# Spatial-reduction softmax attention followed by multi-scale ReLU linear attention on feature maps

A Trainium2 kernel in Tile, and a series of changes to it. Each change is traced through the code, then its result is given.

`first_pass` runs the softmax attention, produces the query, key and value planes and expanded convolution weights in DRAM scratch, and sums its denominators into `seen` to test them against bounds. `second_pass` loads `planes` and `wtd`, lets `paired` build differences of neighbouring cells on VectorE and copy the odd columns on GpSimd, and lets `convolve` multiply them on TensorE into three PSUM banks per call. ScalarE and VectorE combine those banks into `kt` and `vts`, which `summed` multiplies into key-value sums and `replicated` spreads and stores in `repd`. `third_pass` applies these sums to the queries and projects the result. Pools with tagged slots hold all tiles, and the dependencies between tiles order the engines.

## The inputs

The reference program's inputs, by name, type and shape:

~~~text
x: float32 [8, 256, 64, 64]
L0_conv_w_q: float32 [256, 256]
L0_conv_w_kv: float32 [512, 256]
L0_conv_w_sr: float32 [256, 256, 4, 4]
L0_conv_norm_g: float32 [256]
L0_conv_norm_b: float32 [256]
L0_conv_w_out: float32 [256, 256]
L0_conv_gamma_s: float32 [1]
L1_conv_w_qkv: float32 [768, 256]
L1_conv_w_dw: float32 [768, 1, 5, 5]
L1_conv_w_pw: float32 [96, 8, 8]
L1_conv_w_proj: float32 [256, 512]
L1_conv_bn_gamma: float32 [256]
L1_conv_bn_beta: float32 [256]
L1_conv_bn_mean: float32 [256]
L1_conv_bn_var: float32 [256]
~~~

## The kernel

This version passes the check below. Parts that the changes do not touch are left out, as marked.

~~~python
from contextlib import ExitStack
from types import SimpleNamespace
import concourse.bass as bass
import concourse.tile as tile
from concourse import mybir
from concourse._compat import with_exitstack
from concourse.masks import make_identity
F32 = mybir.dt.float32
AF = mybir.ActivationFunctionType
ALU = mybir.AluOpType
AX = mybir.AxisListType
P = 128
C = 256
HH = WW = 64
HW = HH * WW
R = 4
NB = HH // R
NK = NB * NB
HEADS = 8
D0 = C // HEADS
D1 = 8
NH = P // D1
KS = 5
QB = 512
NG = HW // QB
LN_EPS = 1e-6
BN_EPS = 1e-6
ATT_EPS = 1e-15
E_BUFS = 12
SUM_MAX = 1e17
INVERSE_MAX = 1e25
PW = WW + KS - 1
RS = 16
NS = HH // RS
BR = QB // WW
PE_TAPS = 6
# ... lines 37 to 53 left out
):
    nc = tc.nc
    B = x.shape[0]
    const = ctx.enter_context(tc.tile_pool(name="g_const", bufs=1))
    xpool = ctx.enter_context(tc.tile_pool(name="g_xpool", bufs=2))
    one = ctx.enter_context(tc.tile_pool(name="g_one", bufs=1))
    two = ctx.enter_context(tc.tile_pool(name="g_two", bufs=2))
    psum = ctx.enter_context(tc.tile_pool(name="g_psum", bufs=1, space=bass.MemoryType.PSUM))
    def bank(name):
        return psum.tile([P, 512], F32, tag="mm", name=name, bufs=4)
    def load_x(b):
        xt = xpool.tile([P, 2, HW], F32, tag="x", name=f"x_g")
        src = x[b].rearrange("(c p) n -> p c n", p=P)
        for i in range(4):
            n = HW // 4
            nc.sync.dma_start(xt[:, :, i * n : (i + 1) * n], src[:, :, i * n : (i + 1) * n])
        return xt
    def load(src, name):
        t = const.tile(list(src.shape), F32, tag=name, name=name)
        nc.sync.dma_start(t, src)
        return t
    wsr = const.tile([P, 2, R * R, C], F32, tag="wsr", name="wsr")
# ... lines 76 to 87 left out
    ident = const.tile([P, P], F32, tag="ident", name="ident")
    make_identity(nc, ident)
    mean_w = const.tile([P, P], F32, tag="mean_w", name="mean_w")
    nc.vector.memset(mean_w, 1.0 / C)
    mhalf = const.tile([P, 2], F32, tag="mhalf", name="mhalf")
    nc.vector.memset(mhalf, -0.5)
    wbd = const.tile([P, 6, P], F32, tag="wbd", name="wbd")
# ... lines 95 to 103 left out
    wtap = const.tile([P, 2, PE_TAPS, P], F32, tag="wtap", name="wtap")
# ... lines 105 to 107 left out
    bn = const.tile([P, 3, 2], F32, tag="bn", name="bn")
# ... lines 109 to 114 left out
    def steps(todo):
        for _ in todo:
            pass
    def keys_values(b, xt, kk, vv):
        taps_x = xt.rearrange("p c (i r j s) -> p c i r j s", r=R, s=R, j=WW // R)
        xr = two.tile([P, 2, NK], F32, tag="e", name=f"xr_g", bufs=4)
# ... lines 121 to 142 left out
        sq = two.tile([P, 2, NK], F32, tag="e", name=f"sq_g", bufs=4)
# ... lines 144 to 156 left out
        rstd = two.tile([P, 2, 2], F32, tag="rstd", name=f"rstd_g")
        nc.vector.tensor_scalar_add(rstd[:, 0], var[:, 0:2], LN_EPS)
        nc.gpsimd.tensor_tensor(rstd[:, 1], rstd[:, 0], mhalf, ALU.pow)
        wide = two.tile([P, 2, P], F32, tag="e", name=f"wide_g", bufs=4)
# ... lines 161 to 163 left out
        for kc in range(2):
            nc.tensor.matmul(rs[:, kc * P : (kc + 1) * P], wide[:, kc], ident, start=True, stop=True)
        yield
        for ci in range(2):
# ... lines 168 to 188 left out
    def layer0(b, xt):
        kk = one.tile([P, 2, NK], F32, tag="kk", name=f"kk_g")
        vv = one.tile([P, 2, C], F32, tag="vv", name=f"vv_g")
        yield from keys_values(b, xt, kk, vv)
        def queries(g, c):
# ... lines 194 to 202 left out
            qs = two.tile([P, QB], F32, tag="q", name=f"q_g_{g}_{c}")
            nc.scalar.mul(qs, ps, D0**-0.5)
            return qs
        def scores(w):
            g, c, h, bp = w["at"]
            rows = slice(h * D0, (h + 1) * D0)
            u = f"g_{g}_{c}_{h}_{bp}"
            sc = psum.tile([P, 2, NK], F32, tag="sc", name=f"sc_{u}", bufs=2)
            for j in range(2):
                blk = 2 * bp + j
                nc.tensor.matmul(
                    sc[:, j], w["q"][rows, blk * P : (blk + 1) * P], kk[rows, c], start=True, stop=True
                )
            nmax = two.tile([P, 2], F32, tag="nmax", name=f"nmax_{u}")
            nc.vector.tensor_reduce(nmax, sc, AX.X, ALU.max, negate=True)
            w["e"] = two.tile([P, 2, NK], F32, tag="e", name=f"e_{u}", bufs=4)
            for j in range(2):
# ... lines 220 to 226 left out
        def turned(w):
            u = "_".join(map(str, w["at"]))
            pt = bank(f"et_g_{u}").rearrange("p (k j n) -> p k j n", k=2, j=2)
            for kc in range(2):
                for j in range(2):
                    nc.tensor.transpose(pt[:, kc, j], w["e"][:, j, kc * P : (kc + 1) * P], ident)
            w["et"] = two.tile([P, 2, 2, P], F32, tag="et", name=f"et_g_{u}", bufs=3)
            nc.scalar.copy(w["et"], pt)
        def valued(w):
            g, c, h, bp = w["at"]
            if h == bp == 0:
                w["group"]["av"] = psum.tile([P, 4, 4, D0], F32, tag="av", name=f"av_g_{g}_{c}")
# ... lines 239 to 248 left out
        def normed(w):
            u = f"g_{w['at'][0]}_{w['at'][1]}"
            rsum = two.tile([P, 4, 4], F32, tag="rsum", name=f"rsum_{u}")
            nc.vector.reciprocal(rsum, w["sums"])
            tok = two.tile([P, 4, 4, D0], F32, tag="tok", name=f"tok_{u}", bufs=3)
            nc.vector.tensor_tensor(
                tok, w["group"]["av"], rsum.unsqueeze(3).to_broadcast([P, 4, 4, D0]), ALU.mult
            )
            return tok
        def rows_again(g, c, tok):
            pt = bank(f"a_g_{g}_{c}")
            for blk in range(4):
                nc.tensor.transpose(
                    pt[:, blk * P : (blk + 1) * P], tok[:, blk].rearrange("p h d -> p (h d)"), ident
                )
            a = two.tile([P, QB], F32, tag="att", name=f"att_g_{g}_{c}")
            nc.scalar.copy(a, pt)
            return a
        def added(g, att):
            cols = slice(g * QB, (g + 1) * QB)
            for oc in range(2):
                ps = bank(f"o_g_{g}_{oc}")
                for c in range(2):
                    nc.tensor.matmul(
                        ps, wout[:, c, oc * P : (oc + 1) * P], att[c], start=(c == 0), stop=(c == 1)
                    )
                nc.vector.scalar_tensor_tensor(
                    xt[:, oc, cols], ps, gam[:, 0:1], xt[:, oc, cols], ALU.mult, ALU.add
                )
# ... lines 278 to 280 left out
        for n in range(len(order) + 6):
            if n < len(order):
                g, c, h, bp = order[n]
                if n % per == 0:
                    u = f"g_{g}_{c}"
                    sums = two.tile([P, 4, 4], F32, tag="sums", name=f"sums_{u}")
                    group = {}
                work[n] = {"at": order[n], "q": q[n // per], "sums": sums, "group": group}
                scores(work[n])
                if n % per == per - 3 and n + per < len(order):
                    q[n // per + 1] = queries(*order[n + per][:2])
            if 0 <= n - 1 < len(order):
                turned(work[n - 1])
            if 0 <= n - 2 < len(order):
                valued(work[n - 2])
                if (n - 2) % per == per - 1:
                    toks[(n - 2) // per] = normed(work[n - 2])
            if n >= 4 and (n - 4) % per == per - 1:
                i = (n - 4) // per
                att[i] = rows_again(i // 2, i % 2, toks.pop(i))
            if n >= 5 and (n - 5) % (2 * per) == 2 * per - 1:
                i = (n - 5) // (2 * per)
                added(i, [att.pop(2 * i), att.pop(2 * i + 1)])
            work.pop(n - 3, None)
            yield
    def qkv_strip(b, xt, chunk, s, made):
        u = f"g_{chunk}_{s}"
        st = two.tile([P, RS + 4, PW], F32, tag="strip", name=f"strip_{u}", bufs=4)
# ... lines 309 to 313 left out
        if s == NS - 1:
            nc.gpsimd.memset(st[:, RS + 2 :, 2 : PW - 2], 0.0)
        lo, hi = max(s * RS - 2, 0), min((s + 1) * RS + 2, HH)
        n_pieces = -(-(hi - lo) // BR)
        cuts = [lo + (hi - lo) * i // n_pieces for i in range(n_pieces + 1)]
        for r0, r1 in zip(cuts, cuts[1:]):
            ps = bank(f"qkv_{u}_{r0}")[:, : (r1 - r0) * WW]
            for ci in range(2):
# ... lines 322 to 327 left out
                )
            at = r0 - s * RS + 2
            nc.scalar.copy(
                st[:, at : at + r1 - r0, 2 : PW - 2], ps.rearrange("p (r w) -> p r w", w=WW)
            )
            yield
    def tap_view(st, tap, row, rows):
        dy, dx = tap // KS, tap % KS
        return st[:, row + dy : row + dy + rows, dx : dx + WW]
    def depthwise(st, dw, chunk, which):
        for i, tap in enumerate(which):
            src, w = tap_view(st, tap, 0, RS), wdw[:, chunk, tap : tap + 1]
            if i == 0:
                nc.vector.tensor_scalar_mul(dw, src, w)
            else:
                nc.vector.scalar_tensor_tensor(dw, src, w, dw, ALU.mult, ALU.add)
            yield
    def inside(name, st, func):
        flat = two.tile([P, RS * WW], F32, tag="flat", name=name)
        nc.scalar.activation(
            flat.rearrange("p (r w) -> p r w", w=WW), st[:, 2 : RS + 2, 2 : PW - 2], func
        )
        return flat
    def kv_sums(b, t, s, strips, dws, sums, kvm):
        if s == 0:
            sums[t] = psum.tile([P, 2, C], F32, tag="kv", name=f"kv_g_{t}")
# ... lines 354 to 357 left out
        for i in range(n_tiles):
            u = f"g_{t}_{s}_{i}"
            pt = bank(f"kvt_{u}").rearrange("p (s k d) -> p s k d", s=2, k=2)
            for j in range(2):
                nc.tensor.transpose(pt[:, 0, j], flats[j][:, i * P : (i + 1) * P], ident)
                nc.tensor.matmul(
                    pt[:, 1, j],
                    dws[j].rearrange("p r w -> p (r w)")[:, i * P : (i + 1) * P],
                    wbd[:, 2 + 2 * j + t],
                    start=True,
                    stop=True,
                )
            kt = two.tile([P, 2, P], F32, tag="kt", name=f"kt_{u}")
            nc.scalar.activation(kt, pt[:, :, 0], AF.Relu)
            vt = two.tile([P, 2, P + 1], F32, tag="vt", name=f"vt_{u}")
# ... lines 373 to 375 left out
            for src in range(2):
                nc.tensor.matmul(
                    kv[:, src, : P + 1],
                    kt[:, src],
                    vt[:, src],
                    start=(s == 0 and i == 0 and src == 0),
                    stop=(s == NS - 1 and i == n_tiles - 1),
                    skip_group_check=True,
                )
        if s == NS - 1:
            for src in range(2):
                m = one.tile([P, P + NH], F32, tag=f"kvm{t}{src}", name=f"kvm_g_{t}_{src}")
# ... lines 388 to 391 left out
    def apply(b, s, xt, strips, dws, kvm):
        qs = {}
        for t in range(2):
            qs[t, 0] = inside(f"q0_g_{s}_{t}", strips[t], AF.Relu)
            qs[t, 1] = dws[t].rearrange("p r w -> p (r w)")
            for k in range(RS // BR):
                ps = bank(f"qa_g_{s}_{t}_{k}")
                cols = slice(k * QB, (k + 1) * QB)
                nc.tensor.matmul(ps, wbd[:, t], qs[t, 1][:, cols], start=True, stop=(PE_TAPS == 0))
                for i, tap in enumerate(pe_taps):
                    nc.tensor.matmul(
                        ps.rearrange("p (r w) -> p r w", w=WW),
                        wtap[:, t, i],
                        tap_view(strips[t], tap, k * BR, BR),
                        start=False,
                        stop=(i == PE_TAPS - 1),
                    )
                nc.scalar.activation(qs[t, 1][:, cols], ps, AF.Relu)
                yield
        for k in range(RS // BR):
            u = f"g_{s}_{k}"
            att = one.tile([P, 4, QB], F32, tag="att1", name=f"att1_{u}")
            tok = None
            for i in range(QB // P + 1):
                last, tok = tok, None
                if i < QB // P:
                    tok = two.tile([P, 2, 2, P], F32, tag="tok", name=f"tok1_{u}_{i}", bufs=3)
                    den = two.tile([P, 2, 2, 2, NH], F32, tag="den", name=f"den_{u}_{i}")
                    rows = slice(k * QB + i * P, k * QB + (i + 1) * P)
                    pns = []
                    for t in range(2):
                        pn = bank(f"n_{u}_{i}_{t}").rearrange("p (s n) -> p s n", s=2)
                        for src in range(2):
                            nc.tensor.matmul(
                                pn[:, src, : P + NH], qs[t, src][:, rows], kvm[t, src], start=True, stop=True
                            )
                        nc.vector.tensor_scalar_add(den[:, 0, t], pn[:, :, P : P + NH], ATT_EPS)
# ... lines 429 to 445 left out
            for oc in range(2):
# ... lines 447 to 451 left out
                y = two.tile([P, QB], F32, tag="y", name=f"y_{u}_{oc}")
# ... lines 453 to 458 left out
    def layer1(b, xt):
# ... lines 460 to 464 left out
        for n, (chunk, s, which) in enumerate(jobs):
            st = ready.pop()
            dw = two.tile([P, RS, WW], F32, tag="dw", name=f"dw_g_{chunk}_{s}", bufs=4)
            ahead = qkv_strip(b, xt, *jobs[n + 1][:2], ready) if n + 1 < len(jobs) else iter(())
            due = 0.0
            for i, _ in enumerate(depthwise(st, dw, chunk, which)):
                due += pace
                while due >= 1.0:
                    next(use, None)
                    due -= 1.0
                if i >= len(which) // 2 and i % 3 == 0:
                    next(ahead, None)
                yield
            steps(ahead)
            pair.append((st, dw))
            if len(pair) == 2:
# ... lines 481 to 483 left out
                if chunk >= 2:
                    use, pace = kv_sums(b, chunk % 2, s, strips, dws, sums, kvm), 0.5
                else:
                    use, pace = apply(b, s, xt, strips, dws, kvm), 0.5
            elif chunk >= 2:
# ... lines 489 to 496 left out
def phase(dy, dx):
    return dy // 2 * 8 + dx // 2 * 4 + dy % 2 * 2 + dx % 2
@with_exitstack
def first_pass(ctx: ExitStack, tc: tile.TileContext, a, fine, planes, x2d, kvd, wtd):
    nc = tc.nc
    B = a.x.shape[0]
    const = ctx.enter_context(tc.tile_pool(name="const", bufs=1))
    xpool = ctx.enter_context(tc.tile_pool(name="xpool", bufs=2))
    two = ctx.enter_context(tc.tile_pool(name="two", bufs=2))
    psum = ctx.enter_context(tc.tile_pool(name="psum", bufs=1, space=bass.MemoryType.PSUM))
    def bank(name):
        return psum.tile([P, 512], F32, tag="mm", name=name, bufs=5)
    def load(src, name):
        t = const.tile(list(src.shape), F32, tag=name, name=name)
        nc.sync.dma_start(t, src)
        return t
    x_tiles = {}
    def load_x(b):
        x_tiles[b] = xpool.tile([P, 2, HW], F32, tag="x", name=f"x_{b}")
        src = a.xp[b].rearrange("(c p) n -> p c n", p=P)
        for s in range(NG):
            cols = slice(s * QB, (s + 1) * QB)
            nc.sync.dma_start(x_tiles[b][:, :, cols], src[:, :, cols])
# ... lines 520 to 528 left out
    ident = const.tile([P, P], F32, tag="ident", name="ident")
    make_identity(nc, ident)
    mean_w = const.tile([P, P], F32, tag="mean_w", name="mean_w")
    nc.vector.memset(mean_w, 1.0 / C)
    ones_w = const.tile([P, D0], F32, tag="ones_w", name="ones_w")
    nc.vector.memset(ones_w, 1.0)
    mhalf = const.tile([P, 2], F32, tag="mhalf", name="mhalf")
    nc.vector.memset(mhalf, -0.5)
    seen = const.tile([P, 4 * B * NG], F32, tag="seen", name="seen")
    vt = const.tile([P, 4, 2, 4, D0 + 1], F32, tag="vt", name="vt")
    nc.gpsimd.memset(vt[:, :, :, :, D0:], 1.0)
    kva = const.tile([P, 2, D0 + 1], F32, tag="kva", name="kva")
    def conv_weights():
        for j in (2, 4, 3, 5, 0, 1):
            n = 6 if j >= 2 else 4
            wd = two.tile([P, 16, 6, 16], F32, tag="wd", name=f"wd_{j}", bufs=1)
            nc.sync.dma_start(wd[:, :, :4], a.w_big[:, j].rearrange("p g (n f) -> p g n f", n=4))
            if n == 6:
                nc.vector.tensor_add(wd[:, :, 4:], wd[:, :, 0:4:2], wd[:, :, 1:4:2])
            for i in range(8):
                w = two.tile([P, 2, 6 * 16, D1], F32, tag="wb", name=f"wb_{j}_{i}", bufs=1)
# ... lines 550 to 559 left out
    def keys_values(b):
        xt = x_tiles[b]
        ln = lambda name: two.tile([P, 2, NK], F32, tag="ln", name=f"{name}_{b}", bufs=3)
        xr = ln("xr")
        ps = psum.tile([P, QB], F32, tag="sr", name=f"sr_{b}").rearrange("p (o k) -> p o k", o=2)
        taps = sorted((phase(dy, dx), dy * R + dx) for dy in range(R) for dx in range(R))
        for f, tap in taps:
            w = two.tile([P, 2, C], F32, tag="wsr", name=f"wsr_{b}_{f}", bufs=4)
            nc.sync.dma_start(w, a.w_sr[:, :, tap])
            for ci in range(2):
                for oc in range(2):
                    nc.tensor.matmul(
# ... lines 572 to 574 left out
                        start=(f == ci == oc == 0),
                        stop=(f == R * R - 1 and ci == 1),
                        skip_group_check=True,
                    )
            yield
# ... lines 580 to 599 left out
        rstd = two.tile([P, 2, 2], F32, tag="rstd", name=f"rstd_{b}")
# ... lines 601 to 606 left out
        for kc in range(2):
            nc.tensor.matmul(rs[:, kc * P : (kc + 1) * P], wide[:, kc, :P], ident, start=True, stop=True)
        for ci in range(2):
            nc.vector.tensor_mul(xr[:, ci], xr[:, ci], rs)
# ... lines 611 to 614 left out
        kk = two.tile([P, 2, NK], F32, tag="kk", name=f"kk_{b}")
        vv = two.tile([P, 2, C], F32, tag="vv", name=f"vv_{b}")
# ... lines 617 to 633 left out
    def queries(b, s, c):
# ... lines 635 to 643 left out
        qs = two.tile([P, QB], F32, tag="q", name=f"q_{b}_{s}_{c}")
        nc.scalar.copy(qs, ps)
        return qs
    def scores(b, s, c, kc, qs):
        scs = [bank(f"sc_{b}_{s}_{c}_{kc}_{h}") for h in range(4)]
        for h in range(4):
            rows = slice(h * D0, (h + 1) * D0)
            nc.tensor.matmul(
                scs[h], kks[b][rows, c, kc * P : (kc + 1) * P], qs[rows], start=True, stop=True
            )
        es = []
        for h in range(4):
            e = two.tile([P, QB], F32, tag="e", name=f"e_{b}_{s}_{c}_{kc}_{h}", bufs=E_BUFS)
# ... lines 657 to 660 left out
    def valued(b, s, c, kc, es):
        if kc == 0:
            sums["av"] = psum.tile([P, QB], F32, tag="av", name=f"av_{b}_{s}_{c}")
        for h in range(4):
            cols = slice(h * D0, (h + 1) * D0)
            nc.tensor.matmul(
                sums["av"][cols],
                vvs[b][:, kc, c * P + h * D0 : c * P + (h + 1) * D0],
                es[h],
                start=(kc == 0),
                stop=(kc == 1),
            )
    def joined(es0, es1):
        for h in range(4):
            nc.gpsimd.tensor_tensor(es0[h], es0[h], es1[h], ALU.add)
    def counted(b, s, c, es):
        sums["den"] = psum.tile([P, QB], F32, tag="den", name=f"den_{b}_{s}_{c}")
        for h in range(4):
            nc.tensor.matmul(sums["den"][h * D0 : (h + 1) * D0], ones_w, es[h], start=True, stop=True)
    def normed(b, s, c):
        av, den = sums["av"], sums["den"]
        i = 2 * ((b * NG + s) * 2 + c)
        att = two.tile([P, QB], F32, tag="att", name=f"att_{b}_{s}_{c}", bufs=4)
        r = two.tile([P, QB], F32, tag="rden", name=f"rden_{b}_{s}_{c}")
        nc.scalar.copy(att, av)
        nc.vector.reciprocal(r, den)
        nc.vector.tensor_mul(att, att, r)
        nc.scalar.activation(den, den, AF.Copy, accum_out=seen[:, i : i + 1])
        nc.scalar.activation(den, r, AF.Copy, accum_out=seen[:, i + 1 : i + 2])
        return att
    def added(b, s, att, oc):
        xt, cols = x_tiles[b], slice(s * QB, (s + 1) * QB)
        ps = bank(f"o_{b}_{s}_{oc}")
        for c in range(2):
            nc.tensor.matmul(ps, wout[:, c, oc * P : (oc + 1) * P], att[c], start=(c == 0), stop=(c == 1))
        nc.vector.scalar_tensor_tensor(
            xt[:, oc, cols], ps, gam[:, 0:1], xt[:, oc, cols], ALU.mult, ALU.add
        )
        nc.sync.dma_start(x2d[b][oc * P : (oc + 1) * P, cols], xt[:, oc, cols])
    def new_stage(b, s):
        st = two.tile([P, 6, 2, NB + 1, NB + 1], F32, tag="stage", name=f"stage_{b}_{s}")
        row, col = (0 if s // 4 else NB), (0 if s // 2 % 2 else NB)
        v = st.rearrange("p j f y x -> p (j f) y x")
        nc.gpsimd.memset(v[:, :, row], 0.0)
        nc.gpsimd.memset(v[:, :, :, col], 0.0)
        return st
    def interior(st, s):
        y, x = s // 4, s // 2 % 2
        return st[:, :, :, y : y + NB, x : x + NB]
    def qkv(b, s, st, j):
# ... lines 711 to 722 left out
        else:
            if j == 2:
                flats[b, s] = two.tile([P, 4, QB], F32, tag="flat", name=f"flat_{b}_{s}", bufs=1)
            flat = flats[b, s][:, j - 2]
            if j % 2:
                nc.vector.tensor_copy(flat, ps)
            else:
                nc.scalar.copy(flat, ps)
            nc.vector.tensor_copy(dst, flat.rearrange("p (f y x) -> p f y x", f=2, y=NB))
# ... lines 732 to 737 left out
    def turned(b, s, i):
        pt = bank(f"kvt_{b}_{s}_{i}").rearrange("p (j d) -> p j d", j=4)
        for j in range(4):
            nc.tensor.transpose(pt[:, j], flats[b, s][:, j, i * P : (i + 1) * P], ident)
        if i == 0:
            kts[b, s] = two.tile([P, 4, 2, P], F32, tag="kt", name=f"kt_{b}_{s}", bufs=1)
        nc.scalar.activation(kts[b, s][:, i], pt[:, 0:2], AF.Relu)
        nc.vector.tensor_copy(vt[:, i, :, :, :D0], pt[:, 2:4].rearrange("p t (j d) -> p t j d", j=4))
    def summed(b, s):
        kt = kts.pop((b, s))
        kv = bank(f"kv_{b}_{s}")[:, : 2 * (D0 + 1)].rearrange("p (t e) -> p t e", t=2)
        for i in range(4):
            for t in range(2):
                for j in range(4):
                    cols = slice(j * D0, (j + 1) * D0)
                    nc.tensor.matmul(
# ... lines 754 to 757 left out
                        stop=(i == 3),
                        skip_group_check=True,
                    )
        if s == 0:
            nc.vector.tensor_copy(kva, kv)
        else:
            nc.vector.tensor_add(kva, kva, kv)
        if s == NG - 1:
            m = two.tile([P, 2, P + NH], F32, tag="kvm", name=f"kvm_{b}", bufs=1)
# ... lines 767 to 776 left out
        def make_out(oc):
            return lambda: added(b, s, [att[b, s, 0], att[b, s, 1]], oc)
        def make_qkv(j):
            def go():
                if j == 2:
                    stages[b, s] = new_stage(b, s)
                qkv(b, s, stages[b, s], j)
            return go
        def make_turned(i):
            return lambda: turned(b, s, i)
# ... lines 787 to 794 left out
    for n in range(n_all + 7):
# ... lines 796 to 799 left out
        if 0 <= m < n_all:
            valued(*order[m], es[m])
            if order[m][3] == 1:
                counted(*order[m][:3], es.pop(m - 1))
                es.pop(m)
                att[order[m][:3]] = normed(*order[m][:3])
        if n < n_all and kc == 1:
            joined(es[n - 1], es[n])
        if n >= 10 and (n - 10) % 4 == 0:
            summed((n - 10) // 4 // NG, (n - 10) // 4 % NG)
        if n < n_all and kc == 0 and n + 2 < n_all:
            q.pop(n // 2 - 1, None)
            q[n // 2 + 1] = queries(*order[n + 2][:3])
        if n >= 6 and (n - 6) % 4 == 0 and (n - 6) // 4 < B * NG:
            fill += after((n - 6) // 4 // NG, (n - 6) // 4 % NG)
        next(weights, None)
        if n < n_all:
            b, at = n // 32, n % 32
            if b + 1 < B:
                if at == 10 and b > 0:
                    load_x(b + 1)
                if at == 12:
                    ahead = keys_values(b + 1)
                if 12 <= at < 20:
                    next(ahead)
                    next(ahead)
                elif at >= 20:
                    next(ahead, None)
        if fill:
# ... lines 829 to 832 left out
    both = const.tile([P, 2], F32, tag="both", name="both")
    nc.vector.tensor_reduce(both, seen.rearrange("p (n k) -> p k n", k=2), AX.X, ALU.add)
    total = bank("total")[:, :2]
    nc.tensor.matmul(total, mean_w, both, start=True, stop=True)
    fits = const.tile([P, 4], F32, tag="fits", name="fits")
    nc.vector.tensor_scalar(fits[:, 0:1], total[:, 0:1], SUM_MAX / C, None, ALU.is_le)
# ... lines 839 to 841 left out
def spread_sums(nc, m, msk, kva):
    for t in range(m.shape[1]):
        nc.vector.tensor_tensor(
            m[:, t, :P].rearrange("p (j e) -> p j e", e=D0),
            msk.rearrange("p (j e) -> p j e", e=D0),
            kva[:, t : t + 1, :D0].to_broadcast([P, 4, D0]),
            ALU.mult,
        )
        nc.vector.tensor_scalar_mul(m[:, t, P:], msk[:, ::D1], kva[:, t, D0:])
@with_exitstack
def second_pass(ctx: ExitStack, tc: tile.TileContext, a, planes, wtd, repd):
    nc = tc.nc
    B = a.x.shape[0]
    const = ctx.enter_context(tc.tile_pool(name="const2", bufs=1))
    two = ctx.enter_context(tc.tile_pool(name="two2", bufs=2))
    psum = ctx.enter_context(tc.tile_pool(name="psum2", bufs=1, space=bass.MemoryType.PSUM))
    def bank(name):
        return psum.tile([P, 512], F32, tag="mm", name=name, bufs=7)
    units = [(t, k, b) for t in range(2) for k in range(4) for b in range(B)]
    wt, data, cells = {}, {}, {}
    def load_weights(u, src):
        t, k, b = units[u]
        w = two.tile([P, 4, 6 * P], F32, tag="w", name=f"w_{t}_{k}_{src}", bufs=4)
        nc.sync.dma_start(w, wtd[2 + 2 * src + t][:, 4 * k : 4 * k + 4])
        wt[t, k, src] = w
    def load_data(u, src):
        t, k, b = units[u]
        d = two.tile([P, 4, (NB + 1) ** 2], F32, tag="d", name=f"d_{u}_{src}", bufs=6)
        nc.sync.dma_start(d, planes[b, 2 + 2 * src + t][4 * k : 4 * k + 4].rearrange("g p e -> p g e"))
        data[u, src] = d.rearrange("p g (y x) -> p g y x", x=NB + 1)
    def paired(u, src):
        d = data.pop((u, src))
        c = two.tile([P, 3, 4, (NB + 1) * NB // 2], F32, tag="c", name=f"c_{u}_{src}", bufs=3)
        v = c.rearrange("p n g (y x) -> p n g y x", x=NB // 2)
        d0, d1, d2 = (d[:, :, :, i : i + NB - 1 : 2] for i in range(3))
        nc.vector.tensor_sub(v[:, 0], d0, d1)
        nc.vector.tensor_sub(v[:, 1], d2, d1)
        nc.gpsimd.tensor_copy(v[:, 2], d1)
        cells[u, src] = c
    for src in range(2):
        load_weights(0, src)
        load_data(0, src)
    msk = const.tile([P, D0], F32, tag="msk", name="msk")
    nc.sync.dma_start(msk, a.mask4)
    rep_w = const.tile([P, P], F32, tag="rep_w", name="rep_w")
    nc.sync.dma_start(rep_w, a.replicate)
    vts = []
    for i in range(2):
        vts.append(const.tile([P, 2, 16, D0 + 1], F32, tag=f"vt{i}", name=f"vt{i}"))
        nc.gpsimd.memset(vts[i][:, :, :, D0:], 1.0)
    load_data(1, 0)
    load_data(1, 1)
    made, state = {}, {}
    def convolve(u, src):
        t, k, b = units[u]
        c, w = cells.pop((u, src)), wt[t, k, src]
        ps = [bank(f"cv_{u}_{src}_{i}") for i in range(3)]
        for g in range(4):
            for i in range(3):
                for da in range(2):
                    n = 2 * da + i if i < 2 else 4 + da
                    nc.tensor.matmul(
                        ps[i][:, g * P : (g + 1) * P],
                        c[:, i, g, da * (NB // 2) : da * (NB // 2) + P],
                        w[:, g, n * P : (n + 1) * P],
                        start=(da == 0),
                        stop=(da == 1),
                    )
        both = two.tile([P, QB], F32, tag="both", name=f"both_{u}_{src}")
        nc.scalar.copy(both, ps[2])
        if src == 0:
            made[u] = (two.tile([P, 2, 16, D0], F32, tag="kt", name=f"kt_{u}"), vts[u % 2])
        split = lambda ap: ap.rearrange("p (g f o) -> p g f o", g=4, f=16)
        for i in range(2):
            dst = made[u][src][:, i, :, :D0].rearrange("p f (g o) -> p g f o", g=4)
            if src == 0:
                s = two.tile([P, QB], F32, tag="s", name=f"s_{u}_{i}", bufs=3)
                nc.vector.tensor_add(s, ps[i], both)
                nc.scalar.activation(dst, split(s), AF.Relu)
            else:
                nc.vector.tensor_add(dst, split(ps[i]), split(both))
    def summed(u):
        kt, vt = made.pop(u)
        kv = psum.tile([P, QB], F32, tag="kv", name=f"kv_{u}")[:, : D0 + 1]
        for i in range(32):
            cols = slice(i % 4 * D0, (i % 4 + 1) * D0)
            nc.tensor.matmul(
                kv[cols], kt[:, i // 16, i % 16], vt[:, i // 16, i % 16], start=(i < 4), stop=(i >= 28)
            )
        m = two.tile([P, D0 + 4], F32, tag="m", name=f"m_{u}")
        nc.vector.tensor_mul(m[:, :D0], msk, kv[:, :D0])
        nc.vector.tensor_scalar_mul(m[:, D0:], msk[:, ::D1], kv[:, D0:])
        state["m"] = (u, m)
    def replicated():
        u, m = state.pop("m")
        t, k, b = units[u]
        ps = bank(f"rep_{u}")[:, : D0 + 4]
        nc.tensor.matmul(ps, rep_w, m, start=True, stop=True)
        r = two.tile([P, D0 + 4], F32, tag="rep", name=f"rep_{u}")
        nc.scalar.copy(r, ps)
        nc.sync.dma_start(repd[b, t][k], r)
    paired(0, 0)
    paired(0, 1)
    for u in range(len(units)):
        for src in range(2):
# ... lines 947 to 949 left out
            if u + 1 < len(units):
                paired(u + 1, src)
            if units[u][2] == 4 and u + 8 < len(units):
                load_weights(u + 4, src)
            if u > 0:
                if src == 0:
                    summed(u - 1)
                else:
                    replicated()
    summed(len(units) - 1)
    replicated()
@with_exitstack
def third_pass(ctx: ExitStack, tc: tile.TileContext, a, planes, x2d, kvd, wtd, repd, out):
    nc = tc.nc
    B = a.x.shape[0]
    const = ctx.enter_context(tc.tile_pool(name="const3", bufs=1))
    two = ctx.enter_context(tc.tile_pool(name="two3", bufs=2))
    psum = ctx.enter_context(tc.tile_pool(name="psum3", bufs=1, space=bass.MemoryType.PSUM))
    def bank(name):
        return psum.tile([P, 512], F32, tag="mm", name=name, bufs=8)
    wt, data, reps, kvms = {}, {}, {}, {}
    units = [(b, half) for b in range(B) for half in range(2)]
    def load_data(u, i):
        b, half = units[u]
        t, k = i // 4, i % 4
        d = two.tile([P, 4, 9 * (NB + 1)], F32, tag="d", name=f"d_{b}_{half}_{t}_{k}", bufs=5)
        at = 8 * (NB + 1) * half
        nc.sync.dma_start(
            d, planes[b, t][4 * k : 4 * k + 4, :, at : at + 9 * (NB + 1)].rearrange("g p e -> p g e")
        )
        data[u, i] = d.rearrange("p g (y x) -> p g y x", x=NB + 1)
    def load_sums(b):
        kvms[b] = two.tile([P, 2, P + NH], F32, tag="kvm", name=f"kvm_{b}")
        nc.sync.dma_start(kvms[b], kvd[b])
        reps[b] = two.tile([P, 2, 4, D0 + 4], F32, tag="reps", name=f"reps_{b}")
        for t in range(2):
            nc.sync.dma_start(reps[b][:, t], repd[b, t].rearrange("k p n -> p k n"))
    for i in range(8):
        if i < 4:
            load_data(0, i)
        w = const.tile([P, 4, 512], F32, tag=f"w{i}", name=f"w{i}")
        nc.sync.dma_start(w, wtd[i // 4][:, 4 * (i % 4) : 4 * (i % 4) + 4])
        wt[i] = w
        if i == 0:
            load_sums(0)
            pix = const.tile([P, 16], F32, tag="pix", name="pix")
            nc.sync.dma_start(pix, a.pixel)
    vec = const.tile([P, 6, 2], F32, tag="vec", name="vec")
    nc.sync.dma_start(vec, a.vecs)
    wproj = const.tile([P, 4, C], F32, tag="wproj", name="wproj")
    nc.sync.dma_start(wproj, a.w_proj)
    ident = const.tile([P, P], F32, tag="ident", name="ident")
    make_identity(nc, ident)
    mhalf = const.tile([P, 2], F32, tag="mhalf", name="mhalf")
    nc.vector.memset(mhalf, -0.5)
    bn = const.tile([P, 3, 2], F32, tag="bn", name="bn")
# ... lines 1006 to 1012 left out
    def scaled(u):
        b, half = units[u]
        tok = two.tile([P, 16, 2, P], F32, tag="tok", name=f"tok_{b}_{half}")
        toks[u] = tok
        def convolved(i):
# ... lines 1018 to 1020 left out
            for g in range(4):
                for n in range(4):
                    da, db = n // 2, n % 2
                    nc.tensor.matmul(
                        ps[:, g * P : (g + 1) * P].rearrange("p (y x) -> p y x", x=NB),
                        wt[i][:, g, n * P : (n + 1) * P],
                        d[:, g, da : da + 8, db : db + NB],
                        start=(n == 0),
                        stop=(n == 3),
# ... lines 1030 to 1032 left out
            q = two.tile([P, 4, P], F32, tag="qg", name=f"qg_{b}_{half}_{i}", bufs=3)
            nc.scalar.activation(q, ps.rearrange("p (g n) -> p g n", g=4), AF.Relu)
            bd = two.tile([P, 4, P + 16], F32, tag="bd", name=f"bd_{b}_{half}_{i}", bufs=3)
# ... lines 1036 to 1052 left out
        def applied(i, q, bd):
            t, k = i // 4, i % 4
            den = two.tile([P, 2, 4, 16], F32, tag="deng", name=f"deng_{b}_{half}_{i}")
            pns = []
            for j in range(2):
                pn = bank(f"ng_{b}_{half}_{i}_{j}").rearrange("p (h n) -> p h n", h=2)
                for h in range(2):
                    nc.tensor.matmul(
                        pn[:, h, : P + 16], q[:, 2 * j + h], bd[:, 2 * j + h], start=True, stop=True
                    )
                nc.vector.tensor_scalar_add(den[:, 0, 2 * j : 2 * j + 2], pn[:, :, P : P + 16], ATT_EPS)
# ... lines 1064 to 1074 left out
        for i in range(8):
# ... lines 1076 to 1078 left out
            elif u + 1 < len(units):
                load_data(u + 1, i - 4)
            if last is not None:
                applied(i - 1, *last)
            last = now
# ... lines 1084 to 1086 left out
    def projected(u):
        b, half = units[u]
        kvm, tok = kvms[b], toks[u]
        at = 8 * (NB + 1) * half
        dst = out[b].rearrange("(c p) n -> p c n", p=P)
        y = two.tile([P, 2, HW // 2], F32, tag="y", name=f"y_{b}_{half}", bufs=1)
        yv = y.rearrange("p c (y a i x b j) -> p c a b i j y x", y=8, a=2, i=2, x=NB, b=2, j=2)
        def loads(cls):
            raw = two.tile([P, 2, 4, 8 * (NB + 1)], F32, tag="raw", name=f"raw_{b}_{half}_{cls}")
            lo = (NB + 1) * (cls // 2) + at
            for t in range(2):
                nc.sync.dma_start(
                    raw[:, t],
                    planes[b, t].rearrange("g (k i f) e -> g k i f e", k=4, i=D1)[
                        :, cls, :, :, lo : lo + 8 * (NB + 1)
                    ],
                )
            xs = two.tile([P, 2, 4, P], F32, tag="xs", name=f"xs_{b}_{half}_{cls}")
# ... lines 1105 to 1112 left out
        def flat(cls, raw):
            q = two.tile([P, 2, 4, P], F32, tag="q", name=f"q_{b}_{half}_{cls}")
            col = cls % 2
            src = raw.rearrange("p t f (y x) -> p t f y x", x=NB + 1)
            for t in range(2):
                nc.scalar.activation(
                    q[:, t].rearrange("p f (y x) -> p f y x", x=NB),
                    src[:, t, :, :, col : col + NB],
                    AF.Relu,
                )
            return q
        def applied(cls, f, q):
            u = f"{b}_{half}_{cls}_{f}"
            den = two.tile([P, 2, 2, NH], F32, tag="den", name=f"den_{u}")
            pn = bank(f"n_{u}").rearrange("p (t n) -> p t n", t=2)
            for t in range(2):
                nc.tensor.matmul(pn[:, t, : P + NH], q[:, t, f], kvm[:, t], start=True, stop=True)
            nc.vector.tensor_scalar_add(den[:, 0], pn[:, :, P : P + NH], ATT_EPS)
            nc.vector.reciprocal(den[:, 1], den[:, 0])
            tr = two.tile([P, 2, P], F32, tag="tokr", name=f"tokr_{u}", bufs=3)
# ... lines 1133 to 1139 left out
        def turned(cls, f, tr, att):
            pa = bank(f"at_{b}_{half}_{cls}_{f}").rearrange("p (c n) -> p c n", c=4)
            for t in range(2):
                nc.tensor.transpose(pa[:, t], tr[:, t], ident)
                nc.tensor.transpose(pa[:, 2 + t], tok[:, 4 * cls + f, t], ident)
            nc.scalar.copy(att[:, :, f], pa)
        def proj(cls, att, xs, oc):
# ... lines 1147 to 1156 left out
            z = two.tile([P, 4, P], F32, tag="z", name=f"z_{u}")
# ... lines 1158 to 1177 left out
        for cls in range(4):
            att = two.tile([P, 4, 4, P], F32, tag="att", name=f"att_{b}_{half}_{cls}")
            for f in range(4):
                tr = applied(cls, f, flats[cls])
                yield
                if jobs:
                    jobs.pop(0)()
                    yield
                if last is not None:
                    turned(*last)
                    yield
                last = (cls, f, tr, att)
                if f == 0 and cls > 0:
                    p, xs = cls - 1, got.pop(cls - 1)[1]
                    jobs = [lambda p=p, xs=xs, att=was, oc=oc: proj(p, att, xs, oc) for oc in range(2)]
                if f == 1 and cls < 3:
                    got[cls + 1] = loads(cls + 1)
                if f == 2 and cls < 3:
                    flats[cls + 1] = flat(cls + 1, got[cls + 1][0])
            was = att
# ... lines 1198 to 1222 left out
def kernel_body(ctx: ExitStack, tc: tile.TileContext, a, out):
    nc = tc.nc
    B = a.x.shape[0]
    flag = ctx.enter_context(tc.tile_pool(name="flag", bufs=1))
    fine = flag.tile([P, 1], mybir.dt.int32, tag="fine", name="fine")
    dram = ctx.enter_context(tc.tile_pool(name="dram", bufs=1, space=bass.MemoryType.DRAM))
    def scratch(name, shape):
        return dram.tile(shape, F32, tag=name, name=name)
# ... lines 1231 to 1233 left out
    repd = {(b, t): scratch(f"rep_{b}_{t}", [4, P, D0 + 4]) for b in range(B) for t in range(2)}
    wtd = [scratch(f"wt_{j}", [P, 16, (4 if j < 2 else 6) * P]) for j in range(6)]
    first_pass(tc, a, fine, planes, x2d, kvd, wtd)
    second_pass(tc, a, planes, wtd, repd)
# ... lines 1238 to 1244 left out
def _conv(np, w_dw):
    w = np.zeros((4, D1, 4, 6, NH, 4, R * R), np.float32)
    w_dw = w_dw.reshape(6, NH, D1, KS, KS)
    def place(big, small, d):
        return 4 * d + (small if big else 2 + small)
    for k in range(4):
        for f in range(4):
            for n in range(4):
                for dy in range(R):
                    for dx in range(R):
                        ty = place(k // 2, f // 2, n // 2) - dy
                        tx = place(k % 2, f % 2, n % 2) - dx
                        if 0 <= ty < KS and 0 <= tx < KS:
                            w[k, :, f, :, :, n, phase(dy, dx)] = w_dw[:, :, :, ty, tx].transpose(2, 0, 1)
    return w.reshape(P, 6, NH, 4 * R * R)
def _layout(np, a):
    def rows(m):
        m = m.reshape((m.shape[0] // P, P) + m.shape[1:])
        return np.ascontiguousarray(np.swapaxes(m, 0, 1))
    def by_part(m):
        m = m.reshape((C // D1, 3, D1) + m.shape[1:])
        return np.swapaxes(m, 0, 1).reshape((3 * C,) + m.shape[3:])
# ... lines 1267 to 1278 left out
    return {
# ... lines 1280 to 1294 left out
        "mask4": np.tile(np.kron(np.eye(4, dtype=np.float32), np.ones((D1, D1), np.float32)), (4, 1)),
        "replicate": np.tile(np.eye(D1, dtype=np.float32), (NH, R * R)),
        "pixel": np.kron(np.eye(R * R, dtype=np.float32), np.ones((D1, 1), np.float32)),
    }
def build(arrays, out_shape):
    import concourse.bacc as _bacc
    nc = _bacc.Bacc("TRN2", target_bir_lowering=False, num_devices=1, dynamic_dma_scratch_size=1024)
    args = {
        n: nc.dram_tensor(f"in_{n}_dram", a.shape, mybir.dt.from_np(a.dtype), kind="ExternalInput").ap()
        for n, a in arrays.items()
    }
    out = nc.dram_tensor("out_0_dram", out_shape, F32, kind="ExternalOutput").ap()
    with tile.TileContext(nc) as tc:
        kernel_body(tc, SimpleNamespace(**args), out)
    return nc
def kernel(**inputs):
    import numpy as np
    from concourse.bass_utils import run_bass_kernel_spmd
    arrays = _layout(np, {n: np.asarray(v) for n, v in inputs.items()})
    nc = build(arrays, arrays["x"].shape)
    r = run_bass_kernel_spmd(nc, [{f"in_{n}_dram": a for n, a in arrays.items()}], core_ids=[0])
    return r.results[0]["out_0_dram"].reshape(inputs["x"].shape)
~~~

## The check

Each version is built for the chip and then run in the instruction-level simulator with its race detector on. The run must end, and the outputs must be finite and agree with the reference within bounds. A version can fail by a data race (a PSUM bank conflict among them), a semaphore race, a deadlock, NaN or inf, wrong values, a read of memory that it has not written, or a refusal by the build. The simulator fills memory that was never written with NaN and refuses most reads of bytes that still belong to an earlier tile. Tile gives a tile its slot at its first write; tiles of one tag take their slots in the order in which the code first writes them, while other ready work may be reordered; a deadlock over slots is found when the kernel is built.

## Change 1, to the kernel above

~~~diff
--- before.py
+++ after.py
@@ -856,7 +856,7 @@
     two = ctx.enter_context(tc.tile_pool(name="two2", bufs=2))
     psum = ctx.enter_context(tc.tile_pool(name="psum2", bufs=1, space=bass.MemoryType.PSUM))
     def bank(name):
-        return psum.tile([P, 512], F32, tag="mm", name=name, bufs=7)
+        return psum.tile([P, 512], F32, tag="mm", name=name, bufs=6)
     units = [(t, k, b) for t in range(2) for k in range(4) for b in range(B)]
     wt, data, cells = {}, {}, {}
     def load_weights(u, src):
~~~

In `second_pass`, the PSUM tag `mm` goes from seven slots to six, while the `kv` tag stays as it is. Two things are to be checked: whether the three `ps` banks of `convolve` and the bank of `replicated` can each get a slot in the order of first writes without a circular wait, and whether every bank is read out before its slot's next tile is written.

`bank` makes [P, 512] F32 tiles, one 2 KiB bank each, so six `mm` slots and one `kv` slot take seven of eight banks. `convolve` opens three and reads them in its own body, by `nc.scalar.copy(both, ps[2])` and one `tensor_add` for each of `ps[0]` and `ps[1]`; `replicated` opens one, read by `nc.scalar.copy(r, ps)`. A tile needs any free slot of the six, and a body opens at most three, so at least three slots are free or hold a tile of an earlier body, whose readers stand earlier in the code. The readers' outputs also wait only backwards: `both` and `s` are used up in the same body, and `kt` and `vts[u % 2]`, two of each, by `summed(u - 1)` in the next iteration. No circle closes.

A slot is released after every access to its tile, so the ScalarE and VectorE reads precede the next tile's first matmul. That matmul has `start` true and overwrites the old sum in its columns, as the `da` 0 matmul of each later column block does. The `start` of a later `g` clears written-bits, not data, and the earlier column block is complete by then.

Verdict: it passes the check.

Result: the version passed the check.

## Change 2, to the kernel above

~~~diff
--- before.py
+++ after.py
@@ -871,7 +871,7 @@
         data[u, src] = d.rearrange("p g (y x) -> p g y x", x=NB + 1)
     def paired(u, src):
         d = data.pop((u, src))
-        c = two.tile([P, 3, 4, (NB + 1) * NB // 2], F32, tag="c", name=f"c_{u}_{src}", bufs=3)
+        c = two.tile([P, 3, 4, (NB + 1) * NB // 2], F32, tag="c", name=f"c_{u}_{src}", bufs=4)
         v = c.rearrange("p n g (y x) -> p n g y x", x=NB // 2)
         d0, d1, d2 = (d[:, :, :, i : i + NB - 1 : 2] for i in range(3))
         nc.vector.tensor_sub(v[:, 0], d0, d1)
~~~

The tag `c`, which holds the tiles that `paired` builds for `convolve`, gets four slots in `second_pass` where it had three. Two things are to be checked: whether four `c` slots fit in SBUF beside `w`, `d` and the other tiles open in `second_pass`, and whether each tile in `cells` keeps its slot until the matmuls of `convolve` have read it.

One `c` tile is 3 · 4 · 136 fp32 values, 6,528 bytes per partition, so four take 26,112. Beside them stand four `w` of 12,288, six `d` of 4,624, two `kt` of 4,096, two `both` and three `s` of 2,048, `vt0` and `vt1` of 4,224, and 1,220 bytes for `msk`, `rep_w`, `m`, `rep` and `fine`. That is about 131,100 bytes, against about 223 KiB usable in a partition with `dynamic_dma_scratch_size=1024`, and the pools of `first_pass` closed when it returned. The slots fit.

`paired` fills a tile with two `tensor_sub` on VectorE and one `tensor_copy` on GpSimd, and `convolve` reads it with 4 · 3 · 2 = 24 matmuls. In the order of first writes, `paired(u + 1, src)` takes the slot of the tile four places back, that of unit `u - 1` and the same `src`. `cells.pop` drops only the Python name; the slot is released after all 24 matmuls. Those matmuls need nothing that `paired(u + 1, src)` makes, so the wait ends and no read meets new data.

Verdict: it passes the check.

Result: the version passed the check.

## Change 3, on top of change 1

~~~diff
--- before.py
+++ after.py
@@ -897,16 +897,23 @@
         c, w = cells.pop((u, src)), wt[t, k, src]
         ps = [bank(f"cv_{u}_{src}_{i}") for i in range(3)]
         for g in range(4):
-            for i in range(3):
-                for da in range(2):
-                    n = 2 * da + i if i < 2 else 4 + da
-                    nc.tensor.matmul(
-                        ps[i][:, g * P : (g + 1) * P],
-                        c[:, i, g, da * (NB // 2) : da * (NB // 2) + P],
-                        w[:, g, n * P : (n + 1) * P],
-                        start=(da == 0),
-                        stop=(da == 1),
-                    )
+            for slot in range(3):
+                for whole in (True, False):
+                    for r in range(2):
+                        i, da = (slot + r) % 3, r if whole else 1 - r
+                        n = 2 * da + i if i < 2 else 4 + da
+                        lo, width = (0, P) if whole else (64 * da, 64)
+                        first = whole and g == 0 and r == (1 if i == 1 else 0)
+                        for m in range(2):
+                            at = da * (NB // 2) + 64 * m
+                            nc.tensor.matmul(
+                                ps[i][64 * m : 64 * m + 64, g * P + lo : g * P + lo + width],
+                                c[64 * r : 64 * r + 64, i, g, at : at + 64],
+                                w[64 * r : 64 * r + 64, g, n * P + lo : n * P + lo + width],
+                                start=first,
+                                stop=(g == 3 and not whole),
+                                skip_group_check=True,
+                            )
         both = two.tile([P, QB], F32, tag="both", name=f"both_{u}_{src}")
         nc.scalar.copy(both, ps[2])
         if src == 0:
~~~

With six `mm` slots, `convolve` splits its matmuls into 64-row, 64-partition pieces, skips some weight blocks, and sets `start` only at `g == 0`, at `r` 1 for `i` 1 and `r` 0 otherwise. Two things are to be checked: whether the weights in the skipped blocks of `w` are all zero, and whether the `start=first` matmul precedes every other write to its half of each `ps[i]`.

In `_conv`, partitions 0–63 have `k // 2` 0, partitions 64–127 have 1, and `n // 2` is `da`. For `r` 0 with `da` 1, `place` gives 6 or 7, so `0 <= ty < KS` needs `dy` 2 or 3, columns 64–127. For `r` 1 with `da` 0 it gives 0 or 1, leaving columns 0–63. The half-width passes read exactly these, so only zeros are skipped.

For `i` 2 the earliest matmul comes at `slot` 1, `r` 1, but `first` asks for `r` 0, so it has no `start`. Five `mm`, `sr`, `av` and `den` slots used all eight banks in `first_pass`, and its matmuls left written-bits set. The matmul into `ps[2]` therefore adds to bytes of an earlier tile, and the read is refused. On a chip, `slot` 2 would also overwrite the `r` 1 products.

A second fault precedes it: between `slot` 0 and 1, row tiles 64 and 0 write `ps[1]` without a wait. The Trainium skill's page "PSUM — Partial Sum Buffer" says that a run with a collision still goes to its end on the chip; the refused read ends this one.

Verdict: it reads memory that it has not written, or goes out of bounds.

Result: the version read memory that it had not written, or went out of bounds.

~~~text
RuntimeError: Attempt to read data for psum tensor cv_0_0_2_16690 (id: 2308) accessed memory that's potentially conflicting with
  - qkv_7_7_1_16593 (line 508, id: 2303)
~~~

## Change 4, on top of change 1

~~~diff
--- before.py
+++ after.py
@@ -897,16 +897,23 @@
         c, w = cells.pop((u, src)), wt[t, k, src]
         ps = [bank(f"cv_{u}_{src}_{i}") for i in range(3)]
         for g in range(4):
-            for i in range(3):
-                for da in range(2):
-                    n = 2 * da + i if i < 2 else 4 + da
-                    nc.tensor.matmul(
-                        ps[i][:, g * P : (g + 1) * P],
-                        c[:, i, g, da * (NB // 2) : da * (NB // 2) + P],
-                        w[:, g, n * P : (n + 1) * P],
-                        start=(da == 0),
-                        stop=(da == 1),
-                    )
+            for slot in range(3):
+                for whole in (True, False):
+                    for r in range(2):
+                        i, da = (slot + r) % 3, r if whole else 1 - r
+                        n = 2 * da + i if i < 2 else 4 + da
+                        lo, width = (0, P) if whole else (64 * da, 64)
+                        first = whole and g == 0 and r == (0 if i == 0 else 1)
+                        for m in range(2):
+                            at = da * (NB // 2) + 64 * m
+                            nc.tensor.matmul(
+                                ps[i][64 * m : 64 * m + 64, g * P + lo : g * P + lo + width],
+                                c[64 * r : 64 * r + 64, i, g, at : at + 64],
+                                w[64 * r : 64 * r + 64, g, n * P + lo : n * P + lo + width],
+                                start=first,
+                                stop=(g == 3 and not whole),
+                                skip_group_check=True,
+                            )
         both = two.tile([P, QB], F32, tag="both", name=f"both_{u}_{src}")
         nc.scalar.copy(both, ps[2])
         if src == 0:
~~~

With six `mm` slots, `convolve` is rewritten as 64-row, 64-partition matmuls over part of `w`, with `start` only at `g == 0`, at `r` 0 for `i` 0 and `r` 1 otherwise. Two things are to be checked: whether each half of each `ps[i]` receives its `start=first` matmul before any other, and whether the `whole` and half-width passes together cover every nonzero block of `w`.

`(slot + r) % 3` sends `r` 0 and `r` 1 of `slot` 0 to `ps[0]` and `ps[1]`, and `r` 1 of `slot` 1 to `ps[2]`. These earliest writes are the ones with `r == (0 if i == 0 else 1)`, and the `m` loop starts both halves. In `_conv`, `ty` is in range for `r` 0, `da` 1 only at `dy` 2 and 3, columns 64–127, and for `r` 1, `da` 0 only at `dy` 0 and 1, columns 0–63. The two passes cover every nonzero block.

What decides is the step from `slot` 0 to `slot` 1. `slot` 0 ends with `whole` False, `r` 1: operands on partitions 64–127, output `ps[1]`. `slot` 1 begins with `whole` True, `r` 0: `i` is 1 again, operands on partitions 0–63, output `ps[1]`. Only the `m` 1 matmul stands between the two `m` 0 writes.

Row tiles run concurrently, starting about 4 ns apart, so queue order does not separate them. The Trainium skill's page "PSUM — Partial Sum Buffer" leaves such writes to one bank and quadrant for software to order. No line does, so they race.

Verdict: it fails with a data race.

Result: the version failed with a data race.

~~~text
PsumBankConflict: PSUM bank conflict (core 0): PE WRITE(cv_0_0_1_16689) and the earlier PE WRITE(cv_0_0_1_16689) both use PSUM bank 5, partitions 0-31, and nothing orders them: the earlier instruction is PE instruction #7560 and engine PE is only synchronized with PE instructions through #7553. PSUM collision: two Tensor Engine matmuls from different row tiles (stationary operands at SBUF partitions 64 and 0, tiling mode 64x64) write the same PSUM bank quadrant (partitions 0-63 and 0-63) without ordering. The PE array runs different row tiles of one tiling mode concurrently; on trn2 this is NRT error 1004 (PSUM_COLLISION) at 4 or more fp32 columns per matmul and silently wrong sums at 1-2 columns. Order the two with a semaphore wait, or put them on different banks. (neuron-cc's scheduler fences such pairs, in a pass concourse does not run; Tile serializes the accesses to each PSUM bank.)
[cut]
~~~

## Change 5, on top of change 2

~~~diff
--- before.py
+++ after.py
@@ -856,7 +856,7 @@
     two = ctx.enter_context(tc.tile_pool(name="two2", bufs=2))
     psum = ctx.enter_context(tc.tile_pool(name="psum2", bufs=1, space=bass.MemoryType.PSUM))
     def bank(name):
-        return psum.tile([P, 512], F32, tag="mm", name=name, bufs=7)
+        return psum.tile([P, 512], F32, tag="mm", name=name, bufs=6)
     units = [(t, k, b) for t in range(2) for k in range(4) for b in range(B)]
     wt, data, cells = {}, {}, {}
     def load_weights(u, src):
~~~

With `c` already at four slots, the PSUM tag `mm` of `second_pass` drops from seven slots to six. Two things are to be checked: whether a `mm` slot can always be freed for the next `convolve` or `replicated` bank without waiting on work queued behind it, and whether the reads of `ps` by `nc.scalar.copy` and `tensor_add` finish before their slot is rewritten.

`convolve` asks for three `mm` slots and `replicated` for one, so of the six slots at least three are free or hold a tile of an earlier call. The readers of such a tile, `nc.scalar.copy(both, ps[2])`, two `tensor_add`, or `nc.scalar.copy(r, ps)`, stand in that call. What the matmuls themselves need lies behind them as well: `c` of unit `u` comes from an earlier `paired`, whose slot, one of four, waits for unit `u - 2`, and `m` comes from `summed`, which reads its single `kv` bank in its own body. Every wait points to earlier code, so a slot can always be freed.

`ps[2]` is read only by ScalarE, `ps[0]` and `ps[1]` only by VectorE, and each [P, 512] F32 tile is a whole 2 KiB bank, so these readers meet in no bank. A slot passes on only after all accesses to its tile, which puts those reads before the next first matmul. That matmul carries `start` at `da` 0, or `start=True` in `replicated`, and overwrites what its columns held. Seven of eight banks are in use.

Verdict: it passes the check.

Result: the version passed the check.

## Change 6, to the kernel above

~~~diff
--- before.py
+++ after.py
@@ -897,16 +897,23 @@
         c, w = cells.pop((u, src)), wt[t, k, src]
         ps = [bank(f"cv_{u}_{src}_{i}") for i in range(3)]
         for g in range(4):
-            for i in range(3):
-                for da in range(2):
-                    n = 2 * da + i if i < 2 else 4 + da
-                    nc.tensor.matmul(
-                        ps[i][:, g * P : (g + 1) * P],
-                        c[:, i, g, da * (NB // 2) : da * (NB // 2) + P],
-                        w[:, g, n * P : (n + 1) * P],
-                        start=(da == 0),
-                        stop=(da == 1),
-                    )
+            for slot in range(3):
+                for whole in (True, False):
+                    for r in range(2):
+                        i, da = (slot + r) % 3, r if whole else 1 - r
+                        n = 2 * da + i if i < 2 else 4 + da
+                        lo, width = (0, P) if whole else (64 * da, 64)
+                        first = whole and g == 0 and r == (0 if i == 0 else 1)
+                        for m in range(2):
+                            at = da * (NB // 2) + 64 * m
+                            nc.tensor.matmul(
+                                ps[i][64 * m : 64 * m + 64, g * P + lo : g * P + lo + width],
+                                c[64 * r : 64 * r + 64, i, g, at : at + 64],
+                                w[64 * r : 64 * r + 64, g, n * P + lo : n * P + lo + width],
+                                start=first,
+                                stop=(g == 3 and not whole),
+                                skip_group_check=True,
+                            )
         both = two.tile([P, QB], F32, tag="both", name=f"both_{u}_{src}")
         nc.scalar.copy(both, ps[2])
         if src == 0:
~~~

Keeping seven `mm` slots, `convolve` issues matmuls on 64-row, 64-partition pieces, reads only some blocks of `w`, and starts each half bank once, at `r` 0 for `i` 0 and `r` 1 otherwise. Two things are to be checked: whether the blocks of `w` not read hold only zeros, and whether `first` marks the earliest matmul into each half of every `ps[i]`.

A half-width pass takes `da` as `1 - r` and 64 columns from `64 * da`. By `_conv`, `r` 0 with `da` 1 means input positions 6 and 7, which reach only `dy` 2 and 3; `phase` puts those in columns 64–127. `r` 1 with `da` 0 means positions 0 and 1, which reach only `dy` 0 and 1, columns 0–63. The blocks not read are zero. `ps[0]` is first written at `slot` 0, `r` 0, `ps[1]` at `slot` 0, `r` 1, and `ps[2]` at `slot` 1, `r` 1; `first` names exactly these, for both `m`.

The rows of the array are the third place. In each `slot` the two values of `r` use different banks, but the bank of `r` 1 becomes the bank of `r` 0 in the next. At `g` 0, `ps[1]` takes a half-width matmul from partitions 64–127, then, with one matmul between, a `whole` one from partitions 0–63, on the same output partitions.

The Trainium skill's page "PSUM — Partial Sum Buffer" states that different row tiles cannot access one bank at once and that software must synchronise them. Nothing here waits, and the array runs row tiles concurrently: the writes race.

Verdict: it fails with a data race.

Result: the version failed with a data race.

~~~text
PsumBankConflict: PSUM bank conflict (core 0): PE WRITE(cv_0_0_1_16689) and the earlier PE WRITE(cv_0_0_1_16689) both use PSUM bank 6, partitions 0-31, and nothing orders them: the earlier instruction is PE instruction #7560 and engine PE is only synchronized with PE instructions through #7553. PSUM collision: two Tensor Engine matmuls from different row tiles (stationary operands at SBUF partitions 64 and 0, tiling mode 64x64) write the same PSUM bank quadrant (partitions 0-63 and 0-63) without ordering. The PE array runs different row tiles of one tiling mode concurrently; on trn2 this is NRT error 1004 (PSUM_COLLISION) at 4 or more fp32 columns per matmul and silently wrong sums at 1-2 columns. Order the two with a semaphore wait, or put them on different banks. (neuron-cc's scheduler fences such pairs, in a pass concourse does not run; Tile serializes the accesses to each PSUM bank.)
[cut]
~~~
